# Causal low-rank attention, then a top-2 mixture of experts, per batch

A Trainium2 kernel in raw Bass, and a series of changes to it. Each change is traced through the code, then its result is given.

The kernel normalises each batch's tokens, projects them through low-rank weights to queries, keys and values for 16 heads, and stacks three bf16 parts of every query and key in `QS` and `KS`, so that one matmul sums six part products. A loop over half-batches `u` runs 22 fills per trip: `att_fill`, `exp` and `pv` work on half-batch `u` while `max_fill` and `maxima` find the row maxima of `u + 1`, which enter the score matmul as two extra rows. Output projection, second norm, router, gates and expert sums of earlier batches are slotted between the fills. Each engine has its own instruction list, and named semaphores with counted waits order all sharing of `MA`, `MB`, `ME`, `SM`, `SA`, `PV` and the SBUF tensors.

## The inputs

The reference program's inputs, by name, type and shape:

~~~text
L0_attn_x: float32 [4, 512, 128]
L0_attn_W_dq: float32 [128, 32]
L0_attn_W_uq: float32 [32, 128]
L0_attn_W_dkv: float32 [128, 32]
L0_attn_W_uk: float32 [32, 128]
L0_attn_W_uv: float32 [32, 128]
L0_attn_W_o: float32 [128, 128]
L0_ffn_We: float32 [8, 128, 128]
L0_ffn_be: float32 [8, 128]
L0_ffn_Wg: float32 [128, 8]
L0_ffn_bg: float32 [8]
~~~

## The kernel

This version passes the check below.

~~~python
from contextlib import ExitStack
import concourse.bass as bass
from concourse import mybir
F32 = mybir.dt.float32
BF16 = mybir.dt.bfloat16
U32 = mybir.dt.uint32
ALU = mybir.AluOpType
ACT = mybir.ActivationFunctionType
AX = mybir.AxisListType
P = 128
SUB = 64
EPS = 1e-5
BIG = 1e30
PARTS = ((0, 0), (0, 1), (1, 0), (0, 2), (2, 0), (1, 1))
AT_XT, AT_C, AT_Q, AT_K, AT_V = 0, 2, 4, 6, 8
AT_OT0, AT_OT1, AT_ONT, AT_Y, AT_X2T, AT_LOG, AT_GT, AT_BIAS = 1, 3, 5, 7, 12, 14, 18, 20
AT_MOE, AT_LN1 = 1, 20
def fill_plan(SUBS, bank):
    plan = []
    for c in range(SUBS, 0, -1):
        m = min(4, bank // (SUB * c))
        m = 4 if m == 3 else m
        m = 2 if m == 2 else m
        for j in range(0, 4, m):
            plan.append((c, j, m))
    return plan
def build(nc, x, W_dq, W_uq, W_dkv, W_uk, W_uv, W_o, We, be, Wg, bg, out):
    B, S, D = x.shape
    C = W_dq.shape[1]
    NE, _, DO = We.shape
    H = 16
    DK = D // H
    T = S // P
    I = S // SUB
    NP = H // 2
    NU = 2 * B
    SCALE = float(DK) ** -0.5
    FILLS = fill_plan(I, S)
    NF = len(FILLS)
    NMF = NF + 1
    NDMA = len(PARTS) * 2 + 1
    with ExitStack() as ctx:
        def sb(name, shape, dt):
            return ctx.enter_context(nc.sbuf_tensor(name, shape, dt))
        def pb(name):
            return ctx.enter_context(nc.psum_tensor(name, [P, 512], F32))
        def sem(name):
            return ctx.enter_context(nc.semaphore(name))
        QS = sb("QS", [P, 2, H, S], BF16)
        KS = sb("KS", [P, 2, H, S], BF16)
        VB = sb("VB", [P, 2, I, NP, 32], F32)
        PR = sb("PR", [P, 2, 4, S], F32)
        X = sb("X", [P, B, T, D], F32)
        TOK = sb("TOK", [P, B, T, D], F32)
        FT = sb("FT", [P, B, T, P], F32)
        CT = sb("CT", [2 * C, B, S], F32)
        OT = sb("OT", [P, B, 2, S], F32)
        PT1 = sb("PT1", [P, 2, 2, S], BF16)
        PT2 = sb("PT2", [P, 2, 2, S], BF16)
        PT3 = sb("PT3", [P, 2, 2, S], BF16)
        RES = sb("RES", [P, 2, 2, S], F32)
        MX = sb("MX", [P, 2, 4, I], F32)
        SH = sb("SH", [4 * I, 2, 2, P], BF16)
        Wd = sb("Wd", [P, 2 * C], F32)
        Wu = sb("Wu", [2 * C, 2, P], F32)
        WP = sb("WP", [2 * C, P], F32)
        Wo = sb("Wo", [P, D], F32)
        WE = sb("WE", [P, NE, DO], F32)
        BE = sb("BE", [NE, DO], F32)
        WG = sb("WG", [P, NE], F32)
        BG = sb("BG", [P, NE], F32)
        ident = sb("ident", [P, P], F32)
        QM = sb("QM", [SUB, S], BF16)
        KM = sb("KM", [SUB, S], BF16)
        ZR = sb("ZR", [P, S], BF16)
        ON = sb("ON", [P, S], BF16)
        mhalf = sb("mhalf", [P, T], F32)
        iota8 = sb("iota8", [P, NE], F32)
        ST6 = sb("ST6", [P, 2, B, T, 6], F32)
        MV = sb("MV", [P, 2, B, T, 2], F32)
        VE = sb("VE", [P, 2, B, T], F32)
        RS = sb("RS", [P, 2, B, T], F32)
        RL = sb("RL", [P, B, 2, 16, 2], F32)
        LG = sb("LG", [P, B, T, NE], F32)
        TOP = sb("TOP", [P, B, T, 8], F32)
        TIX = sb("TIX", [P, B, T, 8], U32)
        TIF = sb("TIF", [P, B, T, 2], F32)
        DF = sb("DF", [P, B, T], F32)
        E1 = sb("E1", [P, B, T], F32)
        DEN = sb("DEN", [P, B, T], F32)
        G12 = sb("G12", [P, B, 2, T], F32)
        OH = sb("OH", [P, B, 2, T, NE], F32)
        GW = sb("GW", [P, B, 2, T, NE], F32)
        G = sb("G", [P, B, T, NE], F32)
        GT = sb("GT", [NE, B, S], F32)
        PROD = sb("PROD", [P, 2, NE, DO], F32)
        SUM4 = sb("SUM4", [P, 4, DO], F32)
        SUM2 = sb("SUM2", [P, 2, DO], F32)
        SUM1 = sb("SUM1", [P, DO], F32)
        SM = [pb("SM0"), pb("SM1")]
        SA = [pb("SA0"), pb("SA1")]
        PV = pb("PV")
        MA = pb("MA")
        MB = pb("MB")
        ME = pb("ME")
        s_w = sem("weights_in")
        s_wp = sem("up_weights_permuted")
        s_x = [sem(f"x_in{b}") for b in range(B)]
        s_const = sem("constants_made")
        s_on1 = sem("one_rows_made")
        s_vz = sem("value_zeros_made")
        s_vone = sem("value_ones_made")
        s_pad = sem("pad_rows_in")
        s_mask = sem("mask_rows_made")
        s_st = [sem("ln1_stats"), sem("ln2_stats")]
        s_mv = [sem("ln1_meanvar"), sem("ln2_meanvar")]
        s_ve = [sem("ln1_var_eps"), sem("ln2_var_eps")]
        s_rs = [sem("ln1_rstd"), sem("ln2_rstd")]
        s_ln = [sem("ln1_out"), sem("ln2_out")]
        s_xtp = sem("xT_in_psum")
        s_xt = sem("xT_copied")
        s_cp = sem("c_in_psum")
        s_c = sem("c_copied")
        s_pp = [sem("q_in_psum"), sem("k_in_psum")]
        s_p1 = [sem("q_part1"), sem("k_part1")]
        s_r = [sem("q_rest"), sem("k_rest")]
        s_p2 = [sem("q_part2"), sem("k_part2")]
        s_p3 = [sem("q_part3"), sem("k_part3")]
        s_vp = sem("v_in_psum")
        s_v = sem("v_copied")
        s_qs = [sem("stacked_in0"), sem("stacked_in1")]
        s_smf = sem("max_bank_filled")
        s_smr = sem("max_bank_read")
        s_hi = sem("shift_high")
        s_sh = [sem("shift_rows_in0"), sem("shift_rows_in1")]
        s_saf = sem("att_bank_filled")
        s_exp = sem("exp_done")
        s_pv = sem("pv_done")
        s_ot = sem("pv_copied")
        s_otp = sem("oT_in_psum")
        s_rl = sem("recip_done")
        s_on = sem("o_normalised")
        s_ontp = sem("onT_in_psum")
        s_ont = sem("onT_copied")
        s_yp = sem("y_in_psum")
        s_x1 = sem("x1_done")
        s_x2tp = sem("x2T_in_psum")
        s_x2t = sem("x2T_copied")
        s_lgp = sem("logits_in_psum")
        s_lg = sem("logits_done")
        s_top = sem("top8_done")
        s_tix = sem("top8_index_done")
        s_df = sem("top_difference")
        s_e1 = sem("top_exp")
        s_gate = sem("gate_steps")
        s_g = sem("gates_done")
        s_gtp = sem("gT_in_psum")
        s_gt = sem("gT_copied")
        s_bp = sem("bias_in_psum")
        s_xb = sem("x1_plus_bias")
        s_mep = [sem("experts_lo_in_psum"), sem("experts_hi_in_psum")]
        s_me = [sem("experts_lo_weighted"), sem("experts_hi_weighted")]
        s_sum = sem("expert_sums")
        s_o = sem("tile_out")
        s_store = sem("stored")
        block = ctx.enter_context(nc.Block())
        def stacked(b):
            return 16 * NDMA * (b // 2 + 1)
        @block.sync
        def _(sp):
            for b in range(B):
                sp.dma_start(X[:, b, :, :], x[b].rearrange("(t p) d -> p t d", p=P)).then_inc(s_x[b], 16)
                if b == 0:
                    sp.dma_start(Wd[:, 0:C], W_dq).then_inc(s_w, 16)
                    sp.dma_start(Wd[:, C:2 * C], W_dkv).then_inc(s_w, 16)
                    sp.dma_start(Wu[0:C, 0, :], W_uq).then_inc(s_w, 16)
                    sp.dma_start(Wu[C:2 * C, 0, :], W_uk).then_inc(s_w, 16)
                    sp.dma_start(Wu[C:2 * C, 1, :], W_uv).then_inc(s_w, 16)
            sp.wait_ge(s_on1, 1)
            for par in range(2):
                sp.dma_start(QS[120:128, par, :, :], ZR[:, :]).then_inc(s_pad, 16)
                sp.dma_start(KS[112:120, par, :, :], ON[:, :]).then_inc(s_pad, 16)
                sp.dma_start(KS[120:128, par, :, :], ZR[:, :]).then_inc(s_pad, 16)
            def stack(b):
                if b >= 2:
                    sp.wait_ge(s_saf, NF * 2 * (b - 1))
                sp.dma_start(QS[112:120, b % 2, :, :], ZR[:, :]).then_inc(s_qs[b % 2], 16)
                for level in range(3):
                    for o in range(2):
                        sp.wait_ge((s_p1, s_p2, s_p3)[level][o], b + 1)
                        src = (PT1, PT2, PT3)[level][:, b % 2, o, :]
                        for n, pair in enumerate(PARTS):
                            if pair[o] == level:
                                r = 64 + 8 * n
                                sp.dma_start((QS, KS)[o][r:r + 8, b % 2, :, :], src).then_inc(s_qs[b % 2], 16)
            def shift_rows(u):
                sp.wait_ge(s_smr, NMF * (u + 1))
                g = u % 2
                for part in range(2):
                    for s in range(2):
                        h = NP * s + 4 * g
                        sp.dma_start(QS[112 + part:113 + part, (u // 2) % 2, h:h + 4, :], SH[:, u % 2, part, SUB * s:SUB * s + SUB]).then_inc(s_sh[u % 2], 16)
            def store(b):
                for t in range(T):
                    sp.wait_ge(s_o, T * b + t + 1)
                    sp.dma_start(out[b, t * P:(t + 1) * P, :], TOK[:, b, t, :]).then_inc(s_store, 16)
            stack(0)
            for u in range(-1, NU):
                b = u // 2
                if u % 2 == 0 and b + 1 < B:
                    stack(b + 1)
                if u % 2 == 1 and b >= 1:
                    store(b - 1)
                if u + 1 < NU:
                    shift_rows(u + 1)
            store(B - 1)
            sp.wait_ge(s_store, 16 * B * T)
        @block.gpsimd
        def _(pool):
            pool.memset(ZR[:, :], 0.0).then_inc(s_const, 1)
            pool.memset(ON[:, :], 0.0).then_inc(s_const, 1)
            pool.memset(ident[:, :], 0.0).then_inc(s_const, 1)
            pool.memset(mhalf[:, :], -0.5).then_inc(s_const, 1)
            pool.wait_ge(s_const, 4)
            pool.memset(ON[0:32, :], 1.0).then_inc(s_on1, 1)
            pool.wait_ge(s_on1, 1)
            pool.affine_select(out=ident[:, :], in_=ident[:, :], compare_op=ALU.not_equal, fill=1.0, base=0,
                               pattern=[[-1, P]], channel_multiplier=1).then_inc(s_const, 1)
            pool.wait_ge(s_const, 5)
            pool.affine_select(out=QM[:, :], in_=ZR[0:SUB, :], compare_op=ALU.not_equal, fill=1.0, base=0,
                               pattern=[[0, I], [-1, SUB]], channel_multiplier=1).then_inc(s_const, 1)
            pool.affine_select(out=KM[:, :], in_=ZR[0:SUB, :], compare_op=ALU.is_ge, fill=-BIG, base=0,
                               pattern=[[0, I], [-1, SUB]], channel_multiplier=1).then_inc(s_const, 1)
            pool.wait_ge(s_const, 7)
            pool.iota(iota8[:, :], pattern=[[1, NE]], base=0, channel_multiplier=0,
                      allow_small_or_imprecise_dtypes=True).then_inc(s_const, 1)
            def rstd(k, b):
                pool.wait_ge(s_ve[k], b + 1)
                pool.tensor_tensor(RS[:, k, b, :], VE[:, k, b, :], mhalf[:, :], ALU.pow).then_inc(s_rs[k], 1)
            def third_parts(b):
                for o in range(2):
                    pool.wait_ge(s_p2[o], b + 1)
                    if b >= 2:
                        pool.wait_ge(s_qs[b % 2], stacked(b - 2))
                    pool.tensor_tensor(PT3[:, b % 2, o, :], RES[:, b % 2, o, :], PT2[:, b % 2, o, :],
                                       ALU.subtract).then_inc(s_p3[o], 1)
            def expert_sums(b, t):
                n = T * b + t
                pr = PROD[:, n % 2, :, :]
                pool.wait_ge(s_me[0], n + 1)
                pool.wait_ge(s_me[1], n + 1)
                pool.tensor_tensor(SUM4[:, :, :], pr[:, 0:4, :], pr[:, 4:8, :], ALU.add).then_inc(s_sum, 1)
                pool.wait_ge(s_sum, 3 * n + 1)
                pool.tensor_tensor(SUM2[:, :, :], SUM4[:, 0:2, :], SUM4[:, 2:4, :], ALU.add).then_inc(s_sum, 1)
                pool.wait_ge(s_sum, 3 * n + 2)
                pool.tensor_tensor(SUM1[:, :], SUM2[:, 0, :], SUM2[:, 1, :], ALU.add).then_inc(s_sum, 1)
                pool.wait_ge(s_sum, 3 * n + 3)
                pool.wait_ge(s_xb, b + 1)
                pool.tensor_tensor(TOK[:, b, t, :], SUM1[:, :], X[:, b, t, :], ALU.add).then_inc(s_o, 1)
                pool.wait_ge(s_o, n + 1)
            rstd(0, 0)
            pool.memset(VB[:, :, :, :, :], 0.0).then_inc(s_vz, 1)
            pool.wait_ge(s_vz, 1)
            pool.memset(VB[0:SUB, :, :, :, 2 * DK:2 * DK + 1], 1.0).then_inc(s_vone, 1)
            pool.wait_ge(s_vone, 1)
            pool.memset(VB[SUB:P, :, :, :, 2 * DK + 1:2 * DK + 2], 1.0).then_inc(s_vone, 1)
            pool.wait_ge(s_vone, 2)
            third_parts(0)
            for u in range(-1, NU):
                b = u // 2
                if u % 2 == 0:
                    if b + 1 < B:
                        third_parts(b + 1)
                    if b >= 1:
                        rstd(1, b - 1)
                else:
                    if b >= 1:
                        for t in range(T):
                            expert_sums(b - 1, t)
                    if b + 2 < B:
                        rstd(0, b + 2)
            rstd(1, B - 1)
            for t in range(T):
                expert_sums(B - 1, t)
        @block.tensor
        def _(pe):
            def xT(b):
                pe.wait_ge(s_const, 5)
                pe.wait_ge(s_ln[0], T * (b + 1))
                if b >= 1:
                    pe.wait_ge(s_v, 2 * b)
                for t in range(T):
                    last = pe.transpose(MA[:, t * P:(t + 1) * P], TOK[:, b, t, :], ident[:, :])
                last.then_inc(s_xtp, 1)
            def down(b):
                pe.wait_ge(s_w, 16 * 10)
                pe.wait_ge(s_xt, b + 1)
                pe.matmul(MA[0:2 * C, :], Wd[:, :], FT[:, b, :, :].rearrange("p t n -> p (t n)"),
                          start=True, stop=True).then_inc(s_cp, 1)
            def up(b, o):
                pe.wait_ge(s_c, b + 1)
                if o == 1:
                    pe.wait_ge(s_r[0], b + 1)
                pe.wait_ge(s_wp, 1)
                pe.matmul(MA[:, :], WP[C * o:C * o + C, :], CT[C * o:C * o + C, b, :], start=True, stop=True).then_inc(s_pp[o], 1)
            def values(b):
                pe.wait_ge(s_r[1], b + 1)
                w = Wu[C:2 * C, 1, :].rearrange("k (p s e) -> k s p e", s=2, e=DK)
                for i in range(I):
                    for s in range(2):
                        last = pe.matmul(MA[SUB * s:SUB * s + SUB, SUB * i:SUB * i + SUB],
                                         CT[C:2 * C, b, SUB * i:SUB * i + SUB], w[:, s], start=True, stop=True)
                last.then_inc(s_vp, 1)
            def max_fill(u, n):
                b, g, F = u // 2, u % 2, NMF * u + n
                if n == 0 and g == 0:
                    pe.wait_ge(s_qs[b % 2], stacked(b))
                    pe.wait_ge(s_mask, 2 * (b % 2 + 1))
                    pe.wait_ge(s_pad, 96)
                if F >= 2:
                    pe.wait_ge(s_smr, F - 1)
                c, j0, m = FILLS[n]
                i, bank = c - 1, SM[F % 2]
                for j in range(m):
                    for rows in ((64, 128), (0, 128)):
                        k0, k1 = (0, SUB * i) if rows[0] else (SUB * i, SUB * c)
                        if k0 == k1:
                            continue
                        for s in range(2):
                            h = NP * s + 4 * g + j0 + j
                            last = pe.matmul(bank[SUB * s:SUB * s + SUB, SUB * c * j + k0:SUB * c * j + k1],
                                             QS[rows[0]:rows[1], b % 2, h, SUB * i:SUB * c],
                                             KS[rows[0]:rows[1], b % 2, h, k0:k1], start=True, stop=True)
                last.then_inc(s_smf, 1)
            def max_turn(u):
                F = NMF * u + NF
                pe.wait_ge(s_smr, F)
                pe.transpose(SM[F % 2][0:4 * I, 0:P], MX[:, u % 2, :, :].rearrange("p j i -> p (j i)"),
                             ident[:, :]).then_inc(s_smf, 1)
            def att_fill(u, n):
                b, g, F = u // 2, u % 2, NF * u + n
                if n == 0:
                    pe.wait_ge(s_sh[u % 2], 64 * (u // 2 + 1))
                if F >= 2:
                    pe.wait_ge(s_exp, F - 1)
                c, j0, m = FILLS[n]
                i, bank = I - c, SA[F % 2]
                for j in range(m):
                    for rows in ((0, 128), (64, 128)):
                        q0, q1 = (0, SUB) if not rows[0] else (SUB, SUB * c)
                        if q0 == q1:
                            continue
                        for s in range(2):
                            h = NP * s + 4 * g + j0 + j
                            last = pe.matmul(bank[SUB * s:SUB * s + SUB, SUB * c * j + q0:SUB * c * j + q1],
                                             KS[rows[0]:rows[1], b % 2, h, SUB * i:SUB * i + SUB],
                                             QS[rows[0]:rows[1], b % 2, h, SUB * i + q0:SUB * i + q1],
                                             start=True, stop=True)
                last.then_inc(s_saf, 1)
            def pv(u, i):
                b, g = u // 2, u % 2
                done = sum(1 for c, _, _ in FILLS if I - c <= i)
                pe.wait_ge(s_exp, NF * u + done)
                if i == 0:
                    pe.wait_ge(s_v, 2 * (b + 1))
                    pe.wait_ge(s_vone, 2)
                    if u >= 1:
                        pe.wait_ge(s_ot, u)
                for j in range(4):
                    last = pe.matmul(PV[32 * j:32 * j + 32, SUB * i:S], VB[:, b % 2, i, 4 * g + j, :],
                                     PR[:, i % 2, j, 0:S - SUB * i], start=(i == 0), stop=(i == I - 1))
                last.then_inc(s_pv, 1)
            def oT(b, half):
                pe.wait_ge(s_ot, 2 * b + 2)
                if half:
                    pe.wait_ge(s_on, 2 * b + 1)
                elif b >= 1:
                    pe.wait_ge(s_me[1], T * b)
                for tt in range(2):
                    t = 2 * half + tt
                    for g in range(2):
                        last = pe.transpose(MB[:, (2 * tt + g) * P:(2 * tt + g + 1) * P],
                                            OT[:, b, g, t * P:(t + 1) * P], ident[:, :])
                last.then_inc(s_otp, 1)
            def onT(b):
                pe.wait_ge(s_on, 2 * b + 2)
                for t in range(T):
                    last = pe.transpose(MB[:, t * P:(t + 1) * P], TOK[:, b, t, :], ident[:, :])
                last.then_inc(s_ontp, 1)
            def y(b):
                if b == 0:
                    pe.wait_ge(s_w, 16 * 10)
                pe.wait_ge(s_ont, b + 1)
                for t in range(T):
                    last = pe.matmul(MB[:, t * D:(t + 1) * D], FT[:, b, t, :], Wo[:, :], start=True, stop=True)
                last.then_inc(s_yp, 1)
            def x2T(b):
                pe.wait_ge(s_ln[1], T * (b + 1))
                for t in range(T):
                    last = pe.transpose(MB[:, t * P:(t + 1) * P], TOK[:, b, t, :], ident[:, :])
                last.then_inc(s_x2tp, 1)
            def logits(b):
                pe.wait_ge(s_x2t, b + 1)
                for t in range(T):
                    last = pe.matmul(MB[:, t * NE:(t + 1) * NE], FT[:, b, t, :], WG[:, :], start=True, stop=True)
                last.then_inc(s_lgp, 1)
            def gT(b):
                pe.wait_ge(s_g, b + 1)
                for t in range(T):
                    last = pe.transpose(MB[0:NE, t * P:(t + 1) * P], G[:, b, t, :], ident[:, :])
                last.then_inc(s_gtp, 1)
            def bias(b):
                pe.wait_ge(s_gt, b + 1)
                for t in range(T):
                    last = pe.matmul(MB[:, t * DO:(t + 1) * DO], GT[:, b, t * P:(t + 1) * P], BE[:, :],
                                     start=True, stop=True)
                last.then_inc(s_bp, 1)
            def experts(b, k):
                t, half = k // 2, k % 2
                n = T * b + t
                if half == 0 and n >= 1:
                    pe.wait_ge(s_me[0], n)
                if half == 1:
                    if t == 0:
                        pe.wait_ge(s_xb, b + 1)
                    else:
                        pe.wait_ge(s_me[1], n)
                pe.matmul((ME, MB)[half][:, :], FT[:, b, t, :],
                          WE[:, 4 * half:4 * half + 4, :].rearrange("p e n -> p (e n)"),
                          start=True, stop=True).then_inc(s_mep[half], 1)
            xT(0)
            down(0)
            up(0, 0)
            up(0, 1)
            values(0)
            for u in range(-1, NU):
                b = u // 2
                for n in range(NF):
                    if u >= 0:
                        att_fill(u, n)
                    if u + 1 < NU:
                        max_fill(u + 1, n)
                    if u >= 0 and n >= 1 and FILLS[n][0] != FILLS[n - 1][0]:
                        pv(u, I - FILLS[n - 1][0])
                    if u % 2 == 0 and b + 1 < B:
                        if n == AT_XT:
                            xT(b + 1)
                        if n == AT_C:
                            down(b + 1)
                        if n == AT_Q:
                            up(b + 1, 0)
                        if n == AT_K:
                            up(b + 1, 1)
                        if n == AT_V:
                            values(b + 1)
                    if u % 2 == 0 and b >= 1:
                        if n == AT_OT0:
                            oT(b - 1, 0)
                        if n == AT_OT1:
                            oT(b - 1, 1)
                        if n == AT_ONT:
                            onT(b - 1)
                        if n == AT_Y:
                            y(b - 1)
                        if n == AT_X2T:
                            x2T(b - 1)
                        if n == AT_LOG:
                            logits(b - 1)
                        if n == AT_GT:
                            gT(b - 1)
                        if n == AT_BIAS:
                            bias(b - 1)
                    if u % 2 == 1 and b >= 1 and n % 2 == AT_MOE % 2 and n // 2 < 2 * T:
                        experts(b - 1, n // 2)
                if u >= 0:
                    pv(u, I - 1)
                if u + 1 < NU:
                    max_turn(u + 1)
            b = B - 1
            oT(b, 0)
            oT(b, 1)
            onT(b)
            y(b)
            x2T(b)
            logits(b)
            gT(b)
            bias(b)
            for k in range(2 * T):
                experts(b, k)
        @block.scalar
        def _(act):
            act.dma_start(Wo[:, :], W_o).then_inc(s_w, 16)
            act.dma_start(WE[:, :, :], We.rearrange("e d o -> d e o")).then_inc(s_w, 16)
            act.dma_start(BE[:, :], be).then_inc(s_w, 16)
            act.dma_start(WG[:, :], Wg).then_inc(s_w, 16)
            act.dma_start(BG[:, :], bg.partition_broadcast(P)).then_inc(s_w, 16)
            def copy_xT(b):
                act.wait_ge(s_xtp, b + 1)
                act.copy(FT[:, b, :, :].rearrange("p t n -> p (t n)"), MA[:, :]).then_inc(s_xt, 1)
            def copy_c(b):
                act.wait_ge(s_cp, b + 1)
                act.copy(CT[:, b, :], MA[0:2 * C, :]).then_inc(s_c, 1)
            def part1(b, o):
                act.wait_ge(s_pp[o], b + 1)
                if b >= 2:
                    act.wait_ge(s_qs[b % 2], stacked(b - 2))
                act.copy(PT1[:, b % 2, o, :], MA[:, :]).then_inc(s_p1[o], 1)
            def copy_v(b):
                act.wait_ge(s_vp, b + 1)
                act.wait_ge(s_vone, 2)
                if b >= 2:
                    act.wait_ge(s_pv, I * 2 * (b - 1))
                for s in range(2):
                    act.copy(VB[SUB * s:SUB * s + SUB, b % 2, :, :, DK * s:DK * s + DK],
                             MA[SUB * s:SUB * s + SUB, :].rearrange("k (i p e) -> k i p e", i=I, e=DK)
                             ).then_inc(s_v, 1)
            def shift_high(u):
                F = NMF * u + NF
                act.wait_ge(s_smf, F + 1)
                if u >= 2:
                    act.wait_ge(s_sh[u % 2], 64 * (u // 2))
                act.mul(SH[:, u % 2, 0, :], SM[F % 2][0:4 * I, 0:P], -1.0).then_inc(s_hi, 1)
            def exp(u, n):
                F = NF * u + n
                c, j0, m = FILLS[n]
                i = I - c
                act.wait_ge(s_saf, F + 1)
                if I * u + i >= 2:
                    act.wait_ge(s_pv, I * u + i - 1)
                act.activation(PR[:, i % 2, j0:j0 + m, 0:SUB * c],
                               SA[F % 2][:, 0:m * SUB * c].rearrange("p (j w) -> p j w", j=m),
                               ACT.Exp, scale=SCALE).then_inc(s_exp, 1)
            def copy_pv(u):
                act.wait_ge(s_pv, I * (u + 1))
                act.copy(OT[:, u // 2, u % 2, :], PV[:, :]).then_inc(s_ot, 1)
            def copy_onT(b):
                act.wait_ge(s_ontp, b + 1)
                act.copy(FT[:, b, :, :].rearrange("p t n -> p (t n)"), MB[:, :]).then_inc(s_ont, 1)
            def copy_x2T(b):
                act.wait_ge(s_x2tp, b + 1)
                act.copy(FT[:, b, :, :].rearrange("p t n -> p (t n)"), MB[:, :]).then_inc(s_x2t, 1)
            def top_exp(b):
                act.wait_ge(s_df, b + 1)
                act.activation(E1[:, b, :], DF[:, b, :], ACT.Exp).then_inc(s_e1, 1)
            def copy_gT(b):
                act.wait_ge(s_gtp, b + 1)
                act.copy(GT[:, b, :], MB[0:NE, :]).then_inc(s_gt, 1)
            def weigh_hi(b, t):
                n = T * b + t
                act.wait_ge(s_mep[1], n + 1)
                act.wait_ge(s_g, b + 1)
                if n >= 2:
                    act.wait_ge(s_o, n - 1)
                for e in range(4):
                    last = act.activation(PROD[:, n % 2, 4 + e, :], MB[:, e * DO:(e + 1) * DO], ACT.Copy,
                                          scale=G[:, b, t, 4 + e:5 + e])
                last.then_inc(s_me[1], 1)
            act.wait_ge(s_w, 16 * 10)
            act.copy(WP[:, :].rearrange("k (e s p) -> k p s e", s=2, p=NP),
                     Wu[:, 0, :].rearrange("k (p s e) -> k p s e", s=2, e=DK)).then_inc(s_wp, 1)
            copy_xT(0)
            copy_c(0)
            part1(0, 0)
            part1(0, 1)
            copy_v(0)
            for u in range(-1, NU):
                b = u // 2
                for n in range(NF):
                    if u >= 0:
                        exp(u, n)
                    if u % 2 == 0 and b + 1 < B:
                        if n == AT_XT:
                            copy_xT(b + 1)
                        if n == AT_C:
                            copy_c(b + 1)
                        if n == AT_Q:
                            part1(b + 1, 0)
                        if n == AT_K:
                            part1(b + 1, 1)
                        if n == AT_V:
                            copy_v(b + 1)
                    if u % 2 == 0 and b >= 1:
                        if n == AT_ONT:
                            copy_onT(b - 1)
                        if n == AT_X2T:
                            copy_x2T(b - 1)
                        if n == AT_LOG + 2:
                            top_exp(b - 1)
                        if n == AT_GT:
                            copy_gT(b - 1)
                    if u % 2 == 1 and b >= 1 and n % 4 == 3 and n // 4 < T:
                        weigh_hi(b - 1, n // 4)
                if u >= 0:
                    copy_pv(u)
                if u + 1 < NU:
                    shift_high(u + 1)
            b = B - 1
            copy_onT(b)
            copy_x2T(b)
            top_exp(b)
            copy_gT(b)
            for t in range(T):
                weigh_hi(b, t)
        @block.vector
        def _(dve):
            def norm(k, b):
                for t in range(T):
                    dve.bn_stats(ST6[:, k, b, t, :], X[:, b, t, :]).then_inc(s_st[k], 1)
                dve.wait_ge(s_st[k], T * (b + 1))
                for t in range(T):
                    dve.bn_aggr(MV[:, k, b, t, :], ST6[:, k, b, t, :]).then_inc(s_mv[k], 1)
                dve.wait_ge(s_mv[k], T * (b + 1))
                dve.tensor_scalar(VE[:, k, b, :], MV[:, k, b, :, 1], EPS, None, ALU.add).then_inc(s_ve[k], 1)
            def norm_out(k, b):
                dve.wait_ge(s_rs[k], b + 1)
                for t in range(T):
                    dve.tensor_scalar(TOK[:, b, t, :], X[:, b, t, :], MV[:, k, b, t, 0:1],
                                      RS[:, k, b, t:t + 1], ALU.subtract, ALU.mult).then_inc(s_ln[k], 1)
            def mask_rows(par):
                dve.wait_ge(s_const, 7)
                for o in range(2):
                    dve.tensor_copy((QS, KS)[o][0:SUB, par, :, :],
                                    (QM, KM)[o][:, :].unsqueeze(1).to_broadcast([SUB, H, S])).then_inc(s_mask, 1)
            def rest(b, o):
                dve.wait_ge(s_p1[o], b + 1)
                if b >= 2:
                    dve.wait_ge(s_qs[b % 2], stacked(b - 2))
                dve.tensor_tensor(RES[:, b % 2, o, :], MA[:, :], PT1[:, b % 2, o, :],
                                  ALU.subtract).then_inc(s_r[o], 1)
                dve.wait_ge(s_r[o], b + 1)
                dve.tensor_copy(PT2[:, b % 2, o, :], RES[:, b % 2, o, :]).then_inc(s_p2[o], 1)
            def maxima(u, n):
                F = NMF * u + n
                c, j0, m = FILLS[n]
                dve.wait_ge(s_smf, F + 1)
                if n == 0 and u >= 2:
                    dve.wait_ge(s_smf, NMF * (u - 1))
                dve.tensor_reduce(MX[:, u % 2, j0:j0 + m, c - 1],
                                  SM[F % 2][:, 0:m * SUB * c].rearrange("p (j w) -> p j w", j=m),
                                  AX.X, ALU.max).then_inc(s_smr, 1)
            def shift_low(u):
                F = NMF * u + NF
                dve.wait_ge(s_hi, u + 1)
                dve.scalar_tensor_tensor(out=SH[:, u % 2, 1, :], in0=SM[F % 2][0:4 * I, 0:P], scalar=-1.0,
                                         in1=SH[:, u % 2, 0, :], op0=ALU.mult, op1=ALU.subtract
                                         ).then_inc(s_smr, 1)
            def normalise(b, half):
                k = 2 * b + half
                dve.wait_ge(s_otp, k + 1)
                o = MB[:, :].rearrange("p (a c) -> p a c", c=32)
                dve.reciprocal(RL[:, b, half, :, :], o[:, :, 2 * DK:2 * DK + 2]).then_inc(s_rl, 1)
                dve.wait_ge(s_rl, k + 1)
                dve.tensor_tensor(
                    TOK[:, b, 2 * half:2 * half + 2, :].rearrange("p t (a s e) -> p (t a) s e", s=2, e=DK),
                    o[:, :, 0:2 * DK].rearrange("p a (s e) -> p a s e", s=2),
                    RL[:, b, half, :, :].unsqueeze(3).to_broadcast([P, 16, 2, DK]), ALU.mult).then_inc(s_on, 1)
            def residual(b):
                dve.wait_ge(s_yp, b + 1)
                xb = X[:, b, :, :].rearrange("p t d -> p (t d)")
                dve.tensor_tensor(xb, MB[:, :], xb, ALU.add).then_inc(s_x1, 1)
                dve.wait_ge(s_x1, b + 1)
            def router(b):
                if b == 0:
                    dve.wait_ge(s_w, 16 * 10)
                dve.wait_ge(s_lgp, b + 1)
                dve.tensor_tensor(LG[:, b, :, :], MB[:, 0:T * NE].rearrange("p (t e) -> p t e", t=T),
                                  BG[:, :].unsqueeze(1).to_broadcast([P, T, NE]), ALU.add).then_inc(s_lg, 1)
                dve.wait_ge(s_lg, b + 1)
                for t in range(T):
                    dve.max(TOP[:, b, t, :], LG[:, b, t, :]).then_inc(s_top, 1)
                dve.wait_ge(s_top, T * (b + 1))
                dve.tensor_tensor(DF[:, b, :], TOP[:, b, :, 1], TOP[:, b, :, 0], ALU.subtract).then_inc(s_df, 1)
                for t in range(T):
                    dve.max_index(TIX[:, b, t, :], TOP[:, b, t, :], LG[:, b, t, :]).then_inc(s_tix, 1)
                dve.wait_ge(s_tix, T * (b + 1))
                dve.tensor_copy(TIF[:, b, :, :], TIX[:, b, :, 0:2]).then_inc(s_gate, 1)
                dve.wait_ge(s_const, 8)
                dve.wait_ge(s_gate, 8 * b + 1)
                for k in range(2):
                    dve.tensor_tensor(OH[:, b, k, :, :], iota8[:, :].unsqueeze(1).to_broadcast([P, T, NE]),
                                      TIF[:, b, :, k].unsqueeze(2).to_broadcast([P, T, NE]),
                                      ALU.is_equal).then_inc(s_gate, 1)
            def gates(b):
                dve.wait_ge(s_e1, b + 1)
                dve.tensor_scalar(DEN[:, b, :], E1[:, b, :], 1.0, None, ALU.add).then_inc(s_gate, 1)
                dve.wait_ge(s_gate, 8 * b + 4)
                dve.reciprocal(G12[:, b, 0, :], DEN[:, b, :]).then_inc(s_gate, 1)
                dve.wait_ge(s_gate, 8 * b + 5)
                dve.tensor_tensor(G12[:, b, 1, :], E1[:, b, :], G12[:, b, 0, :], ALU.mult).then_inc(s_gate, 1)
                dve.wait_ge(s_gate, 8 * b + 6)
                for k in range(2):
                    dve.tensor_tensor(GW[:, b, k, :, :], OH[:, b, k, :, :],
                                      G12[:, b, k, :].unsqueeze(2).to_broadcast([P, T, NE]),
                                      ALU.mult).then_inc(s_gate, 1)
                dve.wait_ge(s_gate, 8 * b + 8)
                dve.tensor_tensor(G[:, b, :, :], GW[:, b, 0, :, :], GW[:, b, 1, :, :], ALU.add).then_inc(s_g, 1)
            def add_bias(b):
                dve.wait_ge(s_bp, b + 1)
                xb = X[:, b, :, :].rearrange("p t d -> p (t d)")
                dve.tensor_tensor(xb, MB[:, :], xb, ALU.add).then_inc(s_xb, 1)
            def weigh_lo(b, t):
                n = T * b + t
                dve.wait_ge(s_mep[0], n + 1)
                dve.wait_ge(s_g, b + 1)
                if n >= 2:
                    dve.wait_ge(s_o, n - 1)
                dve.tensor_tensor(PROD[:, n % 2, 0:4, :], ME[:, :].rearrange("p (e o) -> p e o", e=4),
                                  G[:, b, t, 0:4].unsqueeze(2).to_broadcast([P, 4, DO]),
                                  ALU.mult).then_inc(s_me[0], 1)
            dve.wait_ge(s_x[0], 16)
            norm(0, 0)
            norm_out(0, 0)
            mask_rows(0)
            rest(0, 0)
            rest(0, 1)
            mask_rows(1)
            for u in range(-1, NU):
                b = u // 2
                for n in range(NF):
                    if u + 1 < NU:
                        maxima(u + 1, n)
                    if u % 2 == 0 and b + 1 < B:
                        if n == AT_Q:
                            rest(b + 1, 0)
                        if n == AT_K:
                            rest(b + 1, 1)
                    if u % 2 == 0 and b >= 1:
                        if n == AT_OT0:
                            normalise(b - 1, 0)
                        if n == AT_OT1:
                            normalise(b - 1, 1)
                        if n == AT_Y:
                            residual(b - 1)
                            norm(1, b - 1)
                        if n == AT_Y + 2:
                            norm_out(1, b - 1)
                        if n == AT_LOG:
                            router(b - 1)
                        if n == AT_LOG + 2:
                            gates(b - 1)
                        if n == AT_BIAS:
                            add_bias(b - 1)
                    if u % 2 == 1 and b >= 1 and n % 4 == 1 and n // 4 < T:
                        weigh_lo(b - 1, n // 4)
                    if u % 2 == 1 and b + 2 < B:
                        if n == AT_LN1 - 2:
                            dve.wait_ge(s_x[b + 2], 16)
                            norm(0, b + 2)
                        if n == AT_LN1:
                            norm_out(0, b + 2)
                if u + 1 < NU:
                    shift_low(u + 1)
            b = B - 1
            normalise(b, 0)
            normalise(b, 1)
            residual(b)
            norm(1, b)
            norm_out(1, b)
            router(b)
            gates(b)
            add_bias(b)
            for t in range(T):
                weigh_lo(b, t)
_INS = ["L0_attn_x", "L0_attn_W_dq", "L0_attn_W_uq", "L0_attn_W_dkv", "L0_attn_W_uk", "L0_attn_W_uv",
        "L0_attn_W_o", "L0_ffn_We", "L0_ffn_be", "L0_ffn_Wg", "L0_ffn_bg"]
def kernel(**inputs):
    import numpy as _np
    import concourse.bacc as _bacc
    from concourse import mybir as _mybir
    from concourse.bass_utils import run_bass_kernel_spmd as _run
    nc = _bacc.Bacc("TRN2", target_bir_lowering=False, num_devices=1)
    arrays, args = {}, []
    for name in _INS:
        a = _np.ascontiguousarray(inputs[name])
        arrays[f"in_{name}_dram"] = a
        args.append(nc.dram_tensor(f"in_{name}_dram", a.shape, _mybir.dt.from_np(a.dtype), kind="ExternalInput").ap())
    shape = inputs["L0_attn_x"].shape
    args.append(nc.dram_tensor("out_0_dram", shape, _mybir.dt.float32, kind="ExternalOutput").ap())
    build(nc, *args)
    r = _run(nc, [arrays], core_ids=[0])
    return r.results[0]["out_0_dram"]
~~~

## The check

Each version is built for the chip and then run in the instruction-level simulator with its race detector on. The run must end, and the outputs must be finite and agree with the reference within bounds. A version can fail by a data race (a PSUM bank conflict among them), a semaphore race, a deadlock, NaN or inf, wrong values, a read of memory that it has not written, or a refusal by the build. The simulator fills memory that was never written with NaN and refuses most reads of bytes that still belong to an earlier tile.

## Change 1, to the kernel above

~~~diff
--- before.py
+++ after.py
@@ -63,7 +63,6 @@
         SH = sb("SH", [4 * I, 2, 2, P], BF16)
         Wd = sb("Wd", [P, 2 * C], F32)
         Wu = sb("Wu", [2 * C, 2, P], F32)
-        WP = sb("WP", [2 * C, P], F32)
         Wo = sb("Wo", [P, D], F32)
         WE = sb("WE", [P, NE, DO], F32)
         BE = sb("BE", [NE, DO], F32)
@@ -104,10 +103,8 @@
         MB = pb("MB")
         ME = pb("ME")
         s_w = sem("weights_in")
-        s_wp = sem("up_weights_permuted")
         s_x = [sem(f"x_in{b}") for b in range(B)]
         s_const = sem("constants_made")
-        s_on1 = sem("one_rows_made")
         s_vz = sem("value_zeros_made")
         s_vone = sem("value_ones_made")
         s_pad = sem("pad_rows_in")
@@ -176,7 +173,7 @@
                     sp.dma_start(Wu[0:C, 0, :], W_uq).then_inc(s_w, 16)
                     sp.dma_start(Wu[C:2 * C, 0, :], W_uk).then_inc(s_w, 16)
                     sp.dma_start(Wu[C:2 * C, 1, :], W_uv).then_inc(s_w, 16)
-            sp.wait_ge(s_on1, 1)
+            sp.wait_ge(s_const, 2)
             for par in range(2):
                 sp.dma_start(QS[120:128, par, :, :], ZR[:, :]).then_inc(s_pad, 16)
                 sp.dma_start(KS[112:120, par, :, :], ON[:, :]).then_inc(s_pad, 16)
@@ -218,20 +215,18 @@
         @block.gpsimd
         def _(pool):
             pool.memset(ZR[:, :], 0.0).then_inc(s_const, 1)
-            pool.memset(ON[:, :], 0.0).then_inc(s_const, 1)
+            pool.memset(ON[0:32, :], 1.0)
+            pool.memset(ON[32:64, :], 0.0)
+            pool.memset(ON[64:128, :], 0.0).then_inc(s_const, 1)
             pool.memset(ident[:, :], 0.0).then_inc(s_const, 1)
             pool.memset(mhalf[:, :], -0.5).then_inc(s_const, 1)
             pool.wait_ge(s_const, 4)
-            pool.memset(ON[0:32, :], 1.0).then_inc(s_on1, 1)
-            pool.wait_ge(s_on1, 1)
             pool.affine_select(out=ident[:, :], in_=ident[:, :], compare_op=ALU.not_equal, fill=1.0, base=0,
                                pattern=[[-1, P]], channel_multiplier=1).then_inc(s_const, 1)
-            pool.wait_ge(s_const, 5)
             pool.affine_select(out=QM[:, :], in_=ZR[0:SUB, :], compare_op=ALU.not_equal, fill=1.0, base=0,
                                pattern=[[0, I], [-1, SUB]], channel_multiplier=1).then_inc(s_const, 1)
             pool.affine_select(out=KM[:, :], in_=ZR[0:SUB, :], compare_op=ALU.is_ge, fill=-BIG, base=0,
                                pattern=[[0, I], [-1, SUB]], channel_multiplier=1).then_inc(s_const, 1)
-            pool.wait_ge(s_const, 7)
             pool.iota(iota8[:, :], pattern=[[1, NE]], base=0, channel_multiplier=0,
                       allow_small_or_imprecise_dtypes=True).then_inc(s_const, 1)
             def rstd(k, b):
@@ -262,9 +257,7 @@
             pool.memset(VB[:, :, :, :, :], 0.0).then_inc(s_vz, 1)
             pool.wait_ge(s_vz, 1)
             pool.memset(VB[0:SUB, :, :, :, 2 * DK:2 * DK + 1], 1.0).then_inc(s_vone, 1)
-            pool.wait_ge(s_vone, 1)
             pool.memset(VB[SUB:P, :, :, :, 2 * DK + 1:2 * DK + 2], 1.0).then_inc(s_vone, 1)
-            pool.wait_ge(s_vone, 2)
             third_parts(0)
             for u in range(-1, NU):
                 b = u // 2
@@ -293,7 +286,7 @@
                     last = pe.transpose(MA[:, t * P:(t + 1) * P], TOK[:, b, t, :], ident[:, :])
                 last.then_inc(s_xtp, 1)
             def down(b):
-                pe.wait_ge(s_w, 16 * 10)
+                pe.wait_ge(s_w, 16 * 5)
                 pe.wait_ge(s_xt, b + 1)
                 pe.matmul(MA[0:2 * C, :], Wd[:, :], FT[:, b, :, :].rearrange("p t n -> p (t n)"),
                           start=True, stop=True).then_inc(s_cp, 1)
@@ -301,8 +294,8 @@
                 pe.wait_ge(s_c, b + 1)
                 if o == 1:
                     pe.wait_ge(s_r[0], b + 1)
-                pe.wait_ge(s_wp, 1)
-                pe.matmul(MA[:, :], WP[C * o:C * o + C, :], CT[C * o:C * o + C, b, :], start=True, stop=True).then_inc(s_pp[o], 1)
+                w = Wu[C * o:C * o + C, 0, :].rearrange("k (p s e) -> k e s p", s=2, e=DK)
+                pe.matmul(MA[:, :], w, CT[C * o:C * o + C, b, :], start=True, stop=True).then_inc(s_pp[o], 1)
             def values(b):
                 pe.wait_ge(s_r[1], b + 1)
                 w = Wu[C:2 * C, 1, :].rearrange("k (p s e) -> k s p e", s=2, e=DK)
@@ -555,9 +548,6 @@
                     last = act.activation(PROD[:, n % 2, 4 + e, :], MB[:, e * DO:(e + 1) * DO], ACT.Copy,
                                           scale=G[:, b, t, 4 + e:5 + e])
                 last.then_inc(s_me[1], 1)
-            act.wait_ge(s_w, 16 * 10)
-            act.copy(WP[:, :].rearrange("k (e s p) -> k p s e", s=2, p=NP),
-                     Wu[:, 0, :].rearrange("k (p s e) -> k p s e", s=2, e=DK)).then_inc(s_wp, 1)
             copy_xT(0)
             copy_c(0)
             part1(0, 0)
~~~

The change deletes `WP` and its permuting copy, has `up` read `Wu` through a rearranged view, lowers the wait on `s_w` in `down` to 80, splits the `ON` memset and drops several Pool waits. Two things are to be checked: whether `s_w` at 80 implies that `Wd` and `Wu` have landed, and whether the `Wu` view gives `up` the column order `WP` held.

`s_w` collects ten DMAs of 16, 160 in all. Five on SP fill `Wd` and `Wu`; five on the scalar queue fill `Wo`, `WE`, `BE`, `WG` and `BG`. A count of 80 can come from either group, so `pe.wait_ge(s_w, 16 * 5)` does not imply that `Wd` or `Wu` has landed. That is a fault of execution. So is the `ON[32:64, :]` memset, which puts Q7 core 0 on partitions 32-47 with no wait after the `ZR` memset.

`WP` held column 16p + 8s + e of `Wu` at column 16e + 8s + p. The view `"k (p s e) -> k e s p"` walks e, s, p, so the order agrees. Its free dimensions have steps 1, 8, 16 and counts 8, 2, 8. Neighbours merge only where the outer step equals inner step times inner count: 1 is not 8 * 2, and 8 is not 16 * 8.

Three free dimensions remain, and `w` is the stationary operand, which must be a [K, M] pattern with one. The build stops at `up(0, 0)`, before anything executes.

Verdict: the build refuses it.

Result: the version was refused by the build.

~~~text
AssertionError: matmul: the stationary operand (lhsT) lowers to [[256, 32], [1, 8], [8, 2], [16, 8]], which must be a [K, M] pattern with exactly one free dimension (got 4 dims including the partition dim); slice or rearrange lhsT so its free dims merge (the compiler back end: "RHS AP can only have one free dimension")
  line 769, in kernel: build(nc, *args)
  line 278, in build: @block.tensor
  line 426, in _: up(0, 0)
  line 298, in up: pe.matmul(MA[:, :], w, CT[C * o:C * o + C, b, :], start=True, stop=True).then_inc(s_pp[o], 1)
~~~

## Change 2, to the kernel above

~~~diff
--- before.py
+++ after.py
@@ -107,7 +107,6 @@
         s_wp = sem("up_weights_permuted")
         s_x = [sem(f"x_in{b}") for b in range(B)]
         s_const = sem("constants_made")
-        s_on1 = sem("one_rows_made")
         s_vz = sem("value_zeros_made")
         s_vone = sem("value_ones_made")
         s_pad = sem("pad_rows_in")
@@ -176,7 +175,7 @@
                     sp.dma_start(Wu[0:C, 0, :], W_uq).then_inc(s_w, 16)
                     sp.dma_start(Wu[C:2 * C, 0, :], W_uk).then_inc(s_w, 16)
                     sp.dma_start(Wu[C:2 * C, 1, :], W_uv).then_inc(s_w, 16)
-            sp.wait_ge(s_on1, 1)
+            sp.wait_ge(s_const, 2)
             for par in range(2):
                 sp.dma_start(QS[120:128, par, :, :], ZR[:, :]).then_inc(s_pad, 16)
                 sp.dma_start(KS[112:120, par, :, :], ON[:, :]).then_inc(s_pad, 16)
@@ -218,20 +217,18 @@
         @block.gpsimd
         def _(pool):
             pool.memset(ZR[:, :], 0.0).then_inc(s_const, 1)
-            pool.memset(ON[:, :], 0.0).then_inc(s_const, 1)
+            pool.memset(ON[0:32, :], 1.0)
+            pool.memset(ON[32:64, :], 0.0)
+            pool.memset(ON[64:128, :], 0.0).then_inc(s_const, 1)
             pool.memset(ident[:, :], 0.0).then_inc(s_const, 1)
             pool.memset(mhalf[:, :], -0.5).then_inc(s_const, 1)
             pool.wait_ge(s_const, 4)
-            pool.memset(ON[0:32, :], 1.0).then_inc(s_on1, 1)
-            pool.wait_ge(s_on1, 1)
             pool.affine_select(out=ident[:, :], in_=ident[:, :], compare_op=ALU.not_equal, fill=1.0, base=0,
                                pattern=[[-1, P]], channel_multiplier=1).then_inc(s_const, 1)
-            pool.wait_ge(s_const, 5)
             pool.affine_select(out=QM[:, :], in_=ZR[0:SUB, :], compare_op=ALU.not_equal, fill=1.0, base=0,
                                pattern=[[0, I], [-1, SUB]], channel_multiplier=1).then_inc(s_const, 1)
             pool.affine_select(out=KM[:, :], in_=ZR[0:SUB, :], compare_op=ALU.is_ge, fill=-BIG, base=0,
                                pattern=[[0, I], [-1, SUB]], channel_multiplier=1).then_inc(s_const, 1)
-            pool.wait_ge(s_const, 7)
             pool.iota(iota8[:, :], pattern=[[1, NE]], base=0, channel_multiplier=0,
                       allow_small_or_imprecise_dtypes=True).then_inc(s_const, 1)
             def rstd(k, b):
@@ -262,9 +259,7 @@
             pool.memset(VB[:, :, :, :, :], 0.0).then_inc(s_vz, 1)
             pool.wait_ge(s_vz, 1)
             pool.memset(VB[0:SUB, :, :, :, 2 * DK:2 * DK + 1], 1.0).then_inc(s_vone, 1)
-            pool.wait_ge(s_vone, 1)
             pool.memset(VB[SUB:P, :, :, :, 2 * DK + 1:2 * DK + 2], 1.0).then_inc(s_vone, 1)
-            pool.wait_ge(s_vone, 2)
             third_parts(0)
             for u in range(-1, NU):
                 b = u // 2
~~~

The change fills `ON` with three memsets on disjoint partitions, only the last incrementing `s_const`, replaces `s_on1` with `s_const`, and drops several Pool waits on `s_const` and `s_vone`. Two things are to be checked: whether `s_const` at 2 orders all three `ON` memsets before the DMAs that read `ON`, and whether `s_const` at 5 and 7 still implies finished `ident`, `QM` and `KM`.

Pool issues `ZR`, `ON[0:32, :]`, `ON[32:64, :]`, `ON[64:128, :]`, `ident`, `mhalf`; `s_const` rises on all but the second and third. The Trainium skill, page "GPSIMD Engine Reference", has an instruction complete only when all eight Q7 cores are done, and each core start the next instruction once its share of the one before is finished. So the second increment, from `ON[64:128, :]`, follows the other two `ON` memsets, and `sp.wait_ge(s_const, 2)` covers them. By the same order 5 means `ident`, 6 `QM` and 7 `KM`.

The fill itself breaks. Cores take groups of 16 partitions counted from an instruction's first partition. In the `ZR` memset core 2 writes partitions 32-47. `ON[32:64, :]` starts at 32, so core 0 writes 32-47. Core 0 can finish its shares of `ZR` and `ON[0:32, :]` while core 2 is still in `ZR`, and no wait stands between.

Two cores then write one partition group together, a hazard on the chip although the bytes differ. Without the wait for `s_vone` at 2, the `VB` memset starting at `SUB` meets `third_parts(0)` likewise, but later in the queue.

Verdict: it fails with a data race.

Result: the version failed with a data race.

~~~text
RaceCondition: Serialization hazard (Pool instruction with Q7 core 2 writing SBUF partitions 32-47 then Pool instruction with Q7 core 0 writing SBUF partitions 32-47): the earlier instruction is Pool instruction #5 and engine Pool is only synchronized with Pool instructions through #4 when the current instruction issues; two Q7 cores both reading, or both writing, the same 16 SBUF partitions at the same time can corrupt data and hang the Pool engine (seen on trn2 hardware). Make the Pool engine wait for the earlier instruction's completion before it issues the current one.
Earlier instruction:
I-221 :  PL Memset out=[dt.bfloat16@ZR_set:[[512, 128], [1, 512]]] mode=Const constant=0  update:S[constants_made]++1
Current instruction:
I-223 :  PL Memset out=[dt.bfloat16@ON_set+16384:[[512, 32], [1, 512]]] mode=Const constant=0 
~~~

## Change 3, to the kernel above

~~~diff
--- before.py
+++ after.py
@@ -226,12 +226,10 @@
             pool.wait_ge(s_on1, 1)
             pool.affine_select(out=ident[:, :], in_=ident[:, :], compare_op=ALU.not_equal, fill=1.0, base=0,
                                pattern=[[-1, P]], channel_multiplier=1).then_inc(s_const, 1)
-            pool.wait_ge(s_const, 5)
             pool.affine_select(out=QM[:, :], in_=ZR[0:SUB, :], compare_op=ALU.not_equal, fill=1.0, base=0,
                                pattern=[[0, I], [-1, SUB]], channel_multiplier=1).then_inc(s_const, 1)
             pool.affine_select(out=KM[:, :], in_=ZR[0:SUB, :], compare_op=ALU.is_ge, fill=-BIG, base=0,
                                pattern=[[0, I], [-1, SUB]], channel_multiplier=1).then_inc(s_const, 1)
-            pool.wait_ge(s_const, 7)
             pool.iota(iota8[:, :], pattern=[[1, NE]], base=0, channel_multiplier=0,
                       allow_small_or_imprecise_dtypes=True).then_inc(s_const, 1)
             def rstd(k, b):
~~~

The change removes the Pool waits for `s_const` at 5 and at 7, so the three `affine_select` instructions and the `iota` issue without waits between them. Two things are to be checked: whether `s_const` at 5 in `xT` and at 7 in `mask_rows` still identifies the writes of `ident`, `QM` and `KM`, and whether each of these Pool instructions reads only data ordered by `s_const` at 4.

`s_const` rises once each for `ZR`, `ON`, `ident` and `mhalf`, then for the select into `ident` (5), into `QM` (6), into `KM` (7) and for `iota` (8). By the Trainium skill, page "GPSIMD Engine Reference", a Pool instruction completes only when all eight Q7 cores are done, idle ones answering too, and each core starts the next instruction once its share of the one before is finished. The increments therefore come in issue order: 5 in `xT` means `ident` is finished, and 7 in `mask_rows` means `QM` and `KM` are.

The select into `ident` reads `ident`; the selects into `QM` and `KM` read `ZR[0:SUB, :]`. Both memsets are among the four increments that `pool.wait_ge(s_const, 4)` requires, and only four are issued ahead of it. `iota` has no tensor input. No instruction of the group reads what another one writes.

All four start at partition 0, so core k has partitions 16k to 16k + 15 in each, and no two cores meet in one group. The `VB` memset that starts at `SUB` stays behind `pool.wait_ge(s_vz, 1)`.

Verdict: it passes the check.

Result: the version passed the check.

## Change 4, to the kernel above

~~~diff
--- before.py
+++ after.py
@@ -579,12 +579,12 @@
                             part1(b + 1, 1)
                         if n == AT_V:
                             copy_v(b + 1)
-                    if u % 2 == 0 and b >= 1:
+                    if u % 2 == 0 and 1 <= b < B:
                         if n == AT_ONT:
                             copy_onT(b - 1)
                         if n == AT_X2T:
                             copy_x2T(b - 1)
-                        if n == AT_LOG + 2:
+                        if n == AT_LOG + 1:
                             top_exp(b - 1)
                         if n == AT_GT:
                             copy_gT(b - 1)
~~~

The change makes the scalar engine call `top_exp` one fill earlier, at `AT_LOG + 1`, and adds an upper bound `b < B` to the guard around that group. Two things are to be checked: whether `s_df` can reach `top_exp`'s wait without any `exp` queued behind it on the scalar engine, and whether the new guard admits every `b` for which the other engines expect `copy_onT`, `copy_x2T`, `top_exp` and `copy_gT`.

`s_df` rises in `router(b - 1)`, at fill 14 on the vector engine, which needs `logits(b - 1)`, at fill 14 on the tensor engine. `NF` is 22. On the way there, `pv(u, 2)` waits for `s_exp` at 22u + 12 and `att_fill(u, 14)` for 22u + 13, so for `exp(u, 12)`. `logits` also needs `copy_x2T`, at fill 12 on the scalar engine. `top_exp` follows `exp(u, 15)`, whose `att_fill(u, 15)` waits for 22u + 14, so for `exp(u, 13)`.

`max_fill` and `maxima` of these fills wait on `s_smr` and `s_smf`, not on `s_exp`. Everything `s_df` needs from the scalar engine is ahead of `top_exp` in its list, so no circle forms. `gates` still takes `s_e1` at fill 16.

`u` ends at `NU - 1`, which is 2B - 1, so `b = u // 2` never exceeds B - 1 and `b < B` is always true. The guard admits b = 1 to B - 1, like `b >= 1` on the tensor and vector engines: batches 0 to B - 2, with batch B - 1 handled after the loop on all three.

Verdict: it passes the check.

Result: the version passed the check.

## Change 5, to the kernel above

~~~diff
--- before.py
+++ after.py
@@ -231,7 +231,6 @@
                                pattern=[[0, I], [-1, SUB]], channel_multiplier=1).then_inc(s_const, 1)
             pool.affine_select(out=KM[:, :], in_=ZR[0:SUB, :], compare_op=ALU.is_ge, fill=-BIG, base=0,
                                pattern=[[0, I], [-1, SUB]], channel_multiplier=1).then_inc(s_const, 1)
-            pool.wait_ge(s_const, 7)
             pool.iota(iota8[:, :], pattern=[[1, NE]], base=0, channel_multiplier=0,
                       allow_small_or_imprecise_dtypes=True).then_inc(s_const, 1)
             def rstd(k, b):
~~~

The change removes the Pool wait for `s_const` at 7, so the `iota` into `iota8` issues directly after the `affine_select` instructions that write `QM` and `KM`. Two things are to be checked: whether `s_const` at 7 in `mask_rows` still implies that both `QM` and `KM` are written, and whether `iota` touches no bytes that the preceding `affine_select` instructions read or write.

`QM` gives the sixth increment of `s_const`, `KM` the seventh and `iota8` the eighth. The selects cover 64 partitions, the work of Q7 cores 0 to 3, so cores 4 to 7 can now reach `iota` early. The Trainium skill, page "GPSIMD Engine Reference", counts an instruction complete only when all eight cores are done. Each core is strict FIFO, so cores 0 to 3 reach `iota` only after their shares of `QM` and `KM`. The eighth increment cannot overtake the seventh, and 7 in `mask_rows` means both tensors are written.

The selects read `ZR[0:SUB, :]` and write `QM` and `KM`. `iota` has no tensor input and writes only `iota8`, a separate tensor, so no byte is shared.

All three start at partition 0, so each core keeps its own 16 partitions: cores that run ahead write `iota8` in 64-127 while the selects stay in 0-63. The reader of `iota8` is `router`, behind `dve.wait_ge(s_const, 8)`. The next Pool instruction, in `rstd(0, 0)`, also starts at 0 and reads `mhalf`, which `pool.wait_ge(s_const, 4)` covers.

Verdict: it passes the check.

Result: the version passed the check.
